# A change to a kernel

A Trainium2 kernel in raw Bass for eight cores. Each change is traced through the code before it is run; then its result is given, and at the end why.

## The inputs

From the reference program:

~~~python
kernel_name = 'mk_macaron_d1_jaxref_1024_852b52'
def setup_inputs(seed: int = 0):
    np.random.seed(seed)
    _w = jnp.asarray
    def _L0_attn_setup():
        import jax, jax.numpy as jnp
        import numpy as np
        N_HEAD = 16
        LATENT = 32
        def _rotate_half(x):
            xe = x[..., ::2]
            xo = x[..., 1::2]
            return jnp.stack((-xo, xe), axis=-1).reshape(x.shape)
        def _rope_tables(T, latent_dim, dtype):
            inv_freq = 1.0 / 10000.0 ** (jnp.arange(0, latent_dim, 2, dtype=jnp.float32) / latent_dim)
            t = jnp.arange(T, dtype=jnp.float32)
            freqs = jnp.outer(t, inv_freq)
            cos = jnp.repeat(jnp.cos(freqs), 2, axis=-1)[:, :latent_dim]
            sin = jnp.repeat(jnp.sin(freqs), 2, axis=-1)[:, :latent_dim]
            return (cos.astype(dtype), sin.astype(dtype))
        key = jax.random.key(seed)
        ks = jax.random.split(key, 14)
        C = 1024
        hd = C // N_HEAD
        L = LATENT
        s = 0.02
        return {'x': jax.random.normal(ks[0], (4, 2048, C), jnp.float32), 'c_attn_w': jax.random.normal(ks[1], (3 * C, C), jnp.float32) * s, 'c_attn_b': jnp.zeros((3 * C,), jnp.float32), 'q2l_w': jax.random.normal(ks[2], (L, hd), jnp.float32) * s, 'q2l_b': jnp.zeros((L,), jnp.float32), 'kv2l_w': jax.random.normal(ks[3], (L, hd), jnp.float32) * s, 'kv2l_b': jnp.zeros((L,), jnp.float32), 'l2o_w': jax.random.normal(ks[4], (hd, L), jnp.float32) * s, 'l2o_b': jnp.zeros((hd,), jnp.float32), 'wqk_w': jax.random.normal(ks[5], (L, L), jnp.float32) * s, 'wqk_b': jnp.zeros((L,), jnp.float32), 'cproj_w': jax.random.normal(ks[6], (C, C), jnp.float32) * s, 'cproj_b': jnp.zeros((C,), jnp.float32)}
    _L0_attn_in = _L0_attn_setup()
    def _L0_ffn_setup():
        import jax, jax.numpy as jnp
        import numpy as np
        R = 64
        key = jax.random.key(seed)
        k1, k2, k3 = jax.random.split(key, 3)
        B, S, D_IN, D_OUT = (8, 4096, 1024, 1024)
        x = jax.random.normal(k1, (B, S, D_IN), dtype=jnp.float32)
        weight = jax.random.normal(k2, (D_OUT, D_IN), dtype=jnp.float32) * (1.0 / np.sqrt(D_IN))
        disha = jax.random.normal(k3, (R, D_OUT), dtype=jnp.float32) * 0.01
        return {'x': x, 'weight': weight, 'disha': disha}
    _L0_ffn_in = _L0_ffn_setup()
    _d = {
        "L0_attn_x": _L0_attn_in["x"],
        "L0_attn_c_attn_w": _L0_attn_in["c_attn_w"],
        "L0_attn_c_attn_b": _L0_attn_in["c_attn_b"],
        "L0_attn_q2l_w": _L0_attn_in["q2l_w"],
        "L0_attn_q2l_b": _L0_attn_in["q2l_b"],
        "L0_attn_kv2l_w": _L0_attn_in["kv2l_w"],
        "L0_attn_kv2l_b": _L0_attn_in["kv2l_b"],
        "L0_attn_l2o_w": _L0_attn_in["l2o_w"],
        "L0_attn_l2o_b": _L0_attn_in["l2o_b"],
        "L0_attn_wqk_w": _L0_attn_in["wqk_w"],
        "L0_attn_wqk_b": _L0_attn_in["wqk_b"],
        "L0_attn_cproj_w": _L0_attn_in["cproj_w"],
        "L0_attn_cproj_b": _L0_attn_in["cproj_b"],
        "L0_ffn_weight": _L0_ffn_in["weight"],
        "L0_ffn_disha": _L0_ffn_in["disha"],
    }
    _x0 = _d["L0_attn_x"]
    _d["L0_attn_x"] = jax.random.normal(jax.random.fold_in(jax.random.key(seed), 1), (32, 2048, 1024), dtype=_x0.dtype)
    del _x0
    return _d
~~~

## The kernel

This version passes the check below. Parts that the changes do not touch are left out, as marked.

~~~python
import math
import numpy as np
import ml_dtypes
import contextlib
import concourse.bass as bass
import concourse.mybir as mybir
from concourse.bass_utils import run_bass_kernel_spmd
F32 = mybir.dt.float32
BF16 = mybir.dt.bfloat16
AF = mybir.ActivationFunctionType
ALU = mybir.AluOpType
AX = mybir.AxisListType
BF = ml_dtypes.bfloat16
N_CORES = 8
D = 1024
LAT = 32
T = 512
NXA = 6
NXC = 5
NX = NXA + NXC
NKV = 5
ISQL = 1.0 / math.sqrt(LAT)
EPS = 1e-5
class Counts:
    def __init__(self, known=None):
        self.known = known
        self.total = {}
        self.marks = {}
        self.seen = {}
        self.sems = {}
    def up(self, sem, key, by=1):
        self.total[sem] = self.total.get(sem, 0) + by
        self.marks[sem, key] = self.total[sem]
        return self.sems[sem], by
    def at(self, sem, key):
        return 1 if self.known is None else self.known.marks[sem, key]
    def wait_ge(self, eng, who, sem, key):
        v = self.at(sem, key)
        if self.known is not None and self.seen.get((who, sem), 0) < v:
            self.seen[who, sem] = v
            eng.wait_ge(self.sems[sem], v)
def _host_consts(seq):
    a = np.arange(0, LAT, 2, dtype=np.float32) / np.float32(LAT)
    inv = (np.float32(1.0) / (np.float32(10000.0) ** a)).astype(np.float32)
    t = np.arange(seq, dtype=np.float32)
    freqs = np.outer(t, inv).astype(np.float32)
    cos = np.repeat(np.cos(freqs), 2, axis=1)[:, :LAT]
    sin = np.repeat(np.sin(freqs), 2, axis=1)[:, :LAT]
    sgn = np.where(np.arange(LAT) % 2 == 0, 1.0, -1.0).astype(np.float32)
    cos4 = np.ascontiguousarray(np.tile(cos.T, (4, 1)))
    sin4 = np.ascontiguousarray(np.tile((sin * sgn[None, :]).T, (4, 1)))
    causal = (np.arange(128)[:, None] <= np.arange(128)[None, :]).astype(np.float32)
    ident = np.eye(128, dtype=np.float32)
    swap = ident[np.arange(128) ^ 1]
    headsum = np.zeros((128, 32), np.float32)
    for r in range(4):
        headsum[32 * r:32 * r + 32, r] = 1.0
    pick = np.zeros((128, 128), np.float32)
    pick[0] = 1.0
    pick[32] = 1.0
    consts = np.concatenate([causal, ident, swap, np.ones((128, 128), np.float32), pick, headsum], axis=1)
    return dict(cos4=cos4.astype(BF), sin4=sin4.astype(BF), consts=consts.astype(BF))
SEMS = (["pe_done", "dve_done", "act_done", "pool_done", "const_in", "small_in", "disha_in",
         "cpb_in", "rope_in", "xt_in"]
        + ["me_in%d" % i for i in range(8)] + ["w_in%d" % i for i in range(12)] + ["cp_in"]
        + ["xin%d" % i for i in range(NX)] + ["out%d" % i for i in range(NX)])
def build_program(bpc, seq):
    counted = Counts()
    _lay_down(bpc, seq, counted)
    final = Counts(counted)
    return _lay_down(bpc, seq, final)
def _ahead(n, ns):
    o = [("F1", 0, 0), ("F1", 0, 1), ("st2", 0), ("F1", 1, 0), ("F1", 1, 1),
         ("ap2", 0), ("st2", 1), ("F1", 2, 0), ("T2", 0), ("F1", 2, 1), ("ap2", 1),
         ("st2", 2), ("F1", 3, 0), ("T2", 1), ("F1", 3, 1), ("ap2", 2), ("st2", 3)]
    if n == 0:
        o += [("T2", 2), ("ap2", 3), ("T2", 3)]
        for m in range(0, 8, 2):
            o += [("QK", m), ("QK", m + 1), ("fold", 8 + m // 2), ("R", m), ("R", m + 1)] + ([("NQ",)] if m == 4 else [])
        o += [("V", 0), ("V", 1), ("NK",), ("V", 2), ("MB",), ("V", 3)]
        for m, k in enumerate([k for k in o if k[0] == "F1"]):
            o.insert(o.index(k) + 1, ("fold", m))
    else:
        o += [("V", 0), ("T2", 2), ("ap2", 3), ("V", 1), ("T2", 3)]
        o += [("QK", 0), ("QK", 1), ("R", 0), ("R", 1), ("QK", 2), ("QK", 3), ("R", 2), ("R", 3), ("QK", 4), ("QK", 5),
              ("R", 4), ("R", 5), ("NQ",), ("QK", 6), ("QK", 7), ("R", 6), ("R", 7), ("V", 2), ("V", 3),
              ("NK",), ("MB",)]
    o = [(k[0], n) + k[1:] for k in o]
    if n == 0:
        o = [("st1", 0, j) for j in range(4)] + o + [("st1", 1, j) for j in range(4) if ns > 1]
    elif n + 1 < ns:
        for j, before in enumerate([("QK", n, 2), ("QK", n, 4), ("QK", n, 6), ("V", n, 2)]):
            o.insert(o.index(before), ("st1", n + 1, j))
    return o
def _behind(n):
    o = [("CP", 0, 0), ("CP", 0, 1), ("st3", 0), ("CP", 1, 0), ("CP", 1, 1), ("ap3", 0), ("st3", 1),
         ("CP", 2, 0), ("T3", 0), ("CP", 2, 1), ("ap3", 1), ("st3", 2), ("F2", 0, 0), ("T3", 1), ("F2", 0, 1),
         ("CP", 3, 0), ("CP", 3, 1), ("ap3", 2), ("st3", 3), ("F2", 1, 0), ("T3", 2), ("F2", 1, 1), ("ap3", 3),
         ("F2", 2, 0), ("T3", 3), ("F2", 2, 1), ("F2", 3, 0), ("F2", 3, 1)]
    return [(k[0], n) + k[1:] for k in o]
TENSOR = {"F1": 8, "QK": 8, "V": 8, "F2": 8, "CP": 5, "R": 3, "T2": 4, "T3": 4, "NQ": 1, "NK": 1, "CF": 3, "CE": 12}
VECTOR = {"st1": 6, "st2": 6, "st3": 6, "ap2": 3, "ap3": 3, "F1": 3, "QK": 6, "V": 3, "CP": 3, "F2": 3,
          "NQ": 3, "NK": 4, "MB": 2, "CF": 3, "CE": 6}
PARTS = {"F1": 4, "QK": 4, "V": 4, "F2": 4, "CP": 2}
def _last(n):
    o = []
    for j in range(4):
        o += [("CP", n, j, 0), ("CP", n, j, 1)] + ([("ap3", n, j - 1)] if j else []) + [("st3", n, j)]
        o += [("T3", n, 0)] if j == 2 else []
    o += [("F2", n, 0, 0), ("T3", n, 1), ("F2", n, 0, 1), ("ap3", n, 3)]
    for j in range(1, 4):
        o += [("F2", n, j, 0)] + ([("T3", n, j + 1)] if j < 3 else []) + [("F2", n, j, 1)]
    return o
def _project():
    return [("CF", 0, g, h) for g in range(4) for h in range(2)] + [("CE", 0, 0), ("CE", 0, 1)]
def _split(o):
    out = []
    for k in o:
        n = PARTS.get(k[0], 1)
        out += [("part", k, p, n) for p in range(n - 1)] + [k]
    return out
def _tensor(k):
    u = k[1] if k[0] == "part" else k
    return TENSOR.get(u[0], 0) / PARTS.get(u[0], 1)
def _vector(k):
    return VECTOR.get(k[0], 0)
def _cost(k):
    return _tensor(k) + 0.5 * _vector(k)
# ... lines 129 to 141 left out
def _behind_of(s, nt, ns):
    if s == ns:
        return [ns - 1]
    if nt < 3:
        return [s - 1] if s >= 1 else []
    t = s % nt
    late = [] if t == 0 else [s - 2, s - 1] if t == nt - 1 else [s - 2]
    return [n for n in late if n >= 0]
def _plan(s, bpc, seq):
    nt = seq // T
    ns = bpc * nt
    def nchunks(m):
        return 4 * (m % nt) + 4
# ... lines 155 to 158 left out
    if s < 0:
        return fill
    held = [("mask", s - 1, 4 * nchunks(s - 1) - 1), ("PV", s - 1, 4 * nchunks(s - 1) - 1), ("end", s - 1, 3)]
    if s == ns:
        return held + [("rinv", s - 1, 3), ("ymul", s - 1, 3)] + fill
# ... lines 164 to 171 left out
    def take(upto, tensor=999, vector=999):
        nonlocal done, i
        while i < len(fill) and done + _cost(fill[i]) / 2 <= upto and tensor > 0 and vector > 0:
            done += _cost(fill[i])
            tensor -= _tensor(fill[i])
            vector -= _vector(fill[i])
            o.append(fill[i])
            i += 1
# ... lines 180 to 183 left out
    for c in range(4 * n):
# ... lines 185 to 192 left out
        if c > 0:
# ... lines 194 to 198 left out
            if c % n == 2 and c > n:
                o.append(("ymul", s, c // n - 1))
        o += [("mask", s, c)] if c + 1 < 4 * n else []
        take(upto)
    return o + fill[i:]
def _lay_down(bpc, seq, K):
    NT = seq // T
    NS = bpc * NT
    NSUB = 4 * NS
    nc = bass.Bass("TRN2", target_bir_lowering=False)
    def dram(name, shape, dt=F32, kind="ExternalInput"):
        return nc.dram_tensor(name, shape, dt, kind=kind).ap()
# ... lines 211 to 218 left out
    NSM = 256 + 192 + 256 + 48 + 8
# ... lines 220 to 225 left out
    def sb(name, shape, dt):
        return st.enter_context(nc.sbuf_tensor(name, shape, dt))
# ... lines 228 to 244 left out
    PT = sb("PT", [128, 3 * 4 * T], BF16)
# ... lines 246 to 270 left out
    PS = st.enter_context(nc.psum_tensor("PS", [128, 4096], F32))
    PSB = PS.bitcast(BF16)
    causal, ident, swap = consts[:, 0:128], consts[:, 128:256], consts[:, 256:384]
    ones, pick, headsum = consts[:, 384:512], consts[:, 512:640], consts[:, 640:672]
    ROPE = ((smalls[:, 0:128], smalls[:, 128:256]), (ident, swap))
# ... lines 276 to 284 left out
    y4 = y_sb.ap().rearrange("p (b g t) -> p b g t", b=3, g=4)
    PT4 = PT.ap().rearrange("p (b r t) -> p b r t", b=3, r=4)
    disha = lnT2.bitcast(F32)
    PS3 = PS.ap().rearrange("p (b w) -> p b w", b=8)
# ... lines 289 to 306 left out
    def bank(i, hi=512):
        return PS[:, 512 * i:512 * i + hi]
    def xa(i, lo=0, hi=1024):
        s = i % NXA
        return x_sb[:, 1024 * s + lo:1024 * s + hi]
    def xc(i, lo=0, hi=1024):
        s = NXA + i % NXC
        return x_sb[:, 1024 * s + lo:1024 * s + hi]
    for s in SEMS:
        K.sems[s] = st.enter_context(nc.semaphore(s))
    plan = [k for s in range(-1, NS + 1) for k in _plan(s, bpc, seq)]
    CHUNKS = [(k[1], k[2]) for k in plan if k[0] == "PV"]
    chunk_no = {k: i for i, k in enumerate(CHUNKS)}
    APPLY = [k for k in plan if k[0] in ("ap2", "ap3")]
    apply_no = {k: i for i, k in enumerate(APPLY)}
    def nchunk(n):
        return 4 * (n % NT) + 4
    step_of = {k: s for s in range(-1, NS + 1) for k in _plan(s, bpc, seq)}
    last_s = {k[1]: k for k in plan if k[0] in ("S", "SA", "SB")}
    def copier(what, n):
        s = step_of[what, n, 0]
        return ("act", "act_done") if s < 0 or s >= NS or s % NT < 2 else ("dve", "dve_done")
    def emptied(k):
        if k[0] in ("T2", "T3"):
            return copier(k[0], k[1])[1], ("ev",) + k
        return "act_done" if k[0] == "R" else "dve_done", ("ev",) + k
    UNITS = [k for k in plan if k[0] in ("F1", "T2", "CP", "T3", "QK", "R", "NQ", "NK", "MB", "V", "F2", "CF", "CE")]
    unit_no = {k: i for i, k in enumerate(UNITS)}
    def dense(k):
        return 6 + unit_no[k] % 2
    def sync_prog(sy):
        def part(i):
            n, j = divmod(i, 4)
            b, t = divmod(n, NT)
            return b, slice(T * t + 128 * j, T * t + 128 * j + 128)
        def load_x(i):
            b, rows = part(i)
            sy.dma_start(out=xa(i), in_=d_x[b, rows, :]).then_inc(*K.up("xin%d" % (i % NXA), i, 16))
        def load_rope(n):
            t = n % NT
            for dst, src in ((cos_sb, d_cos4), (sin_sb, d_sin4)):
                sy.dma_start(out=dst[:], in_=src[:, T * t:T * t + T]).then_inc(*K.up("rope_in", n, 16))
# ... lines 349 to 361 left out
        for i in range(4, min(NXA, NSUB)):
            K.wait_ge(sy, "sync", "dve_done", ("me", i - 3))
            load_x(i)
        K.wait_ge(sy, "sync", "pe_done", ("fold", 0))
        sy.dma_start(out=cpb[0:1, 0:1024], in_=d_cpb).then_inc(*K.up("cpb_in", 0, 16))
        def keep_x1(i):
            K.wait_ge(sy, "sync", "dve_done", ("ev", "F1", i // 4, i % 4, 1))
            sy.dma_start(out=x1_d[i], in_=xa(i)).then_inc(*K.up("out%d" % (i % NXA), i, 16))
        def next_x(i):
            if i + NXA < NSUB:
                K.wait_ge(sy, "sync", "out%d" % (i % NXA), i)
                K.wait_ge(sy, "sync", "dve_done", ("ap2", i // 4, i % 4))
                load_x(i + NXA)
        def load_x1(i):
            s = NXA + i % NXC
            if i >= NXC:
                K.wait_ge(sy, "sync", "out%d" % s, i - NXC)
            else:
                K.wait_ge(sy, "sync", "dve_done", ("me", min(7, s - 3)))
            K.wait_ge(sy, "sync", "out%d" % (i % NXA), i)
            sy.dma_start(out=xc(i), in_=x1_d[i]).then_inc(*K.up("xin%d" % s, i, 16))
        def store(i):
            b, rows = part(i)
            K.wait_ge(sy, "sync", "dve_done", ("ev", "F2", i // 4, i % 4, 1))
            sy.dma_start(out=d_out[b, rows, :], in_=xc(i)).then_inc(*K.up("out%d" % (NXA + i % NXC), i, 16))
        for k in plan:
            if k[0] == "F1" and k[3] == 1:
                keep_x1(4 * k[1] + k[2])
            elif k[0] == "ap2":
                i = 4 * k[1] + k[2]
                next_x(i)
                if i < NXC:
                    load_x1(i)
            elif k[0] == "F2" and k[3] == 1:
                i = 4 * k[1] + k[2]
                if 0 < i and i - 1 + NXC < NSUB:
                    load_x1(i - 1 + NXC)
                store(i)
            elif k[0] == "QK" and k[2] == 7 and k[1] + 1 < NS:
                K.wait_ge(sy, "sync", "dve_done", ("ev", "QK", k[1], 7))
                load_rope(k[1] + 1)
        for j in range(min(NXC, NSUB)):
            K.marks["out%d" % (NXA + j), "last"] = K.total["out%d" % (NXA + j)]
            K.wait_ge(sy, "sync", "out%d" % (NXA + j), "last")
    def pool_prog(pool):
        pool.memset(mhalf[:], -0.5).then_inc(*K.up("pool_done", "const"))
        pool.memset(phalf[:], 0.5).then_inc(*K.up("pool_done", "const"))
        def load_xT(n):
            b, t = divmod(n, NT)
            if n > 0:
                K.wait_ge(pool, "pool", "pe_done", ("F1", n - 1, 3, 1))
            for h in range(2):
                pool.dma_start(out=xT3[:, 4 * h:4 * h + 4, :],
                               in_=d_xT[b, 512 * h:512 * h + 512, T * t:T * t + T].rearrange(
                                   "(d p) t -> p d t", p=128)).then_inc(*K.up("xt_in", n, 16))
        def rstd(what, n, j):
            i = 4 * (int(what[2]) - 1) + j
            f = 4.0 if what == "st1" else 1.0
            K.wait_ge(pool, "pool", "dve_done", (what, n, j))
            pool.tensor_scalar(vv[:, i:i + 1], mv[:, 2 * i + 1:2 * i + 2], f, f * EPS, ALU.mult,
                               ALU.add).then_inc(*K.up("pool_done", ("vv", what, n, j)))
            K.wait_ge(pool, "pool", "pool_done", ("vv", what, n, j))
            pool.tensor_tensor(rs[:, i:i + 1], vv[:, i:i + 1], mhalf[:], ALU.pow).then_inc(
                *K.up("pool_done", ("rs", what, n, j)))
        def square(n, m):
            K.wait_ge(pool, "pool", "act_done", ("ev", "R", n, m))
            if m >= 4:
                K.wait_ge(pool, "pool", "pe_done", ("NQ", n))
            elif n > 0:
                K.wait_ge(pool, "pool", "pe_done", ("NK", n - 1))
            src = qk_dst(n, m)
            pool.tensor_tensor(sq_sb[:, T * (m % 4):T * (m % 4) + T], src, src, ALU.mult).then_inc(
                *K.up("pool_done", ("sq", n, m)))
        def bound(n):
            K.wait_ge(pool, "pool", "dve_done", ("ev", "MB", n))
            pool.tensor_tensor(mroot[:], mx[:], phalf[:], ALU.pow).then_inc(*K.up("pool_done", ("mroot", n)))
            K.wait_ge(pool, "pool", "pool_done", ("mroot", n))
            if n >= 2:
                K.wait_ge(pool, "pool", "act_done", ("exp", n - 2, 4 * nchunk(n - 2) - 1))
            pool.tensor_scalar(bexp[:, 4 * (n % 2):4 * (n % 2) + 4], mroot[:], -1.0, None,
                               ALU.mult).then_inc(*K.up("pool_done", ("bexp", n)))
        def load_slab(k):
            src = d_wattn[128 * k:128 * k + 128, :] if k < 24 else d_cpT[128 * (k - 24):128 * (k - 24) + 128, :]
            pool.dma_start(out=slab(k), in_=src).then_inc(
                *K.up("w_in%d" % (k // 2) if k < 24 else "cp_in", ("slab", k // 2), 16))
        load_xT(0)
        K.wait_ge(pool, "pool", "me_in5", 0)
        for k in range(24):
            load_slab(k)
        for k in plan:
            if k[0] in ("st1", "st2", "st3"):
                rstd(*k)
            elif k == ("fold", 0, 8):
                for i in range(24, 32):
                    load_slab(i)
            elif k[0] == "R":
                square(*k[1:])
            elif k[0] == "MB":
                bound(k[1])
            elif k[0] == "F1" and k[2:] == (3, 1) and k[1] + 1 < NS:
                load_xT(k[1] + 1)
    def parts_of(what):
        return {"S": (0, 4), "SA": (0, 2), "SB": (2, 4)}[what]
    def exp_of(what, n, i):
        half = what == "SA" and ("SA", n, i) in step_of
        return "act_done", ("expA" if half else "exp", n, i)
    def qk_dst(n, m):
        if m < 4:
            return q_sb[:, 2048 * (n % 2) + T * m:2048 * (n % 2) + T * m + T]
        return k_sb[:, 2048 * (n % NKV) + T * (m - 4):2048 * (n % NKV) + T * (m - 4) + T]
    def pe_prog(pe):
        def share(k, p, n):
            return range(8 * p // n, 8 * (p + 1) // n), start_unit(k) if p == 0 else dense(k)
        def start_unit(k):
            u = unit_no[k]
            if u >= 2:
                K.wait_ge(pe, "pe", *emptied(UNITS[u - 2]))
            return dense(k)
        def f1(n, j, h, p=3, of=4):
            ds, bk = share(("F1", n, j, h), p, of)
            K.wait_ge(pe, "pe", "xt_in", n)
            for d in ds:
                if n == 0:
                    K.wait_ge(pe, "pe", "dve_done", ("me", d))
                mm = pe.matmul(bank(bk), xT3[:, d, 128 * j:128 * j + 128],
                               me_w[:, 1024 * d + 512 * h:1024 * d + 512 * h + 512],
                               start=(d == 0), stop=(d == 7))
            if p == of - 1:
                mm.then_inc(*K.up("pe_done", ("F1", n, j, h)))
        def turn(what, n, j):
            bk = start_unit((what, n, j))
            ap = ("ap" + what[1], n, j)
            p = apply_no[ap] % 2
            K.wait_ge(pe, "pe", "dve_done", ap)
            for d in range(8):
                mm = pe.transpose(PSB4[:, bk, d, :], ln_sb[:, 1024 * p + 128 * d:1024 * p + 128 * d + 128], ident)
            mm.then_inc(*K.up("pe_done", (what, n, j)))
        def qk(n, m, p=3, of=4):
            ds, bk = share(("QK", n, m), p, of)
            for j in range(4):
                K.wait_ge(pe, "pe", *emptied(("T2", n, j)))
            if n == 0:
                K.wait_ge(pe, "pe", "act_done", ("fold", m))
            for d in ds:
                mm = pe.matmul(bank(bk), wqk_w[:, 1024 * d + 128 * m:1024 * d + 128 * m + 128],
                               lnT2_3[:, d, :], start=(d == 0), stop=(d == 7))
            if p == of - 1:
                mm.then_inc(*K.up("pe_done", ("QK", n, m)))
        def rope(n, m):
            bk = start_unit(("R", n, m))
            K.wait_ge(pe, "pe", "dve_done", ("ev", "QK", n, m))
            for i, src in enumerate((u_sb, w_sb)):
                mm = pe.matmul(bank(bk), ROPE[m // 4][i], src[:, T * (m % 2):T * (m % 2) + T],
                               start=(i == 0), stop=(i == 1))
            mm.then_inc(*K.up("pe_done", ("R", n, m)))
        def norms(what, n):
            bk = start_unit((what, n))
            K.wait_ge(pe, "pe", "pool_done", ("sq", n, 3 if what == "NQ" else 7))
            for g in range(4):
                mm = pe.matmul(PS[32 * g:32 * g + 32, 512 * bk:512 * bk + 512], headsum,
                               sq_sb[:, T * g:T * g + T], start=True, stop=True, tile_position=(0, 32 * g))
            mm.then_inc(*K.up("pe_done", (what, n)))
        def spread(n):
            bk = start_unit(("MB", n))
            K.wait_ge(pe, "pe", "dve_done", ("diag", n))
            pe.matmul(bank(bk, 128), ones, diag[:], start=True, stop=True).then_inc(*K.up("pe_done", ("MB", n)))
        def value(n, j, p=3, of=4):
            ds, bk = share(("V", n, j), p, of)
            K.wait_ge(pe, "pe", *emptied(("T2", n, j)))
            if n == 0:
                K.wait_ge(pe, "pe", "act_done", ("fold", 11))
            for d in ds:
                mm = pe.matmul(bank(bk), lnT2_3[:, d, 128 * j:128 * j + 128], wv_w[:, 512 * d:512 * d + 512],
                               start=(d == 0), stop=(d == 7))
            if p == of - 1:
                mm.then_inc(*K.up("pe_done", ("V", n, j)))
        def project(n, j, h, p=1, of=2):
            gs, bk = ((0, 1) if p == 0 else (2, 3)), start_unit(("CP", n, j, h)) if p == 0 else dense(("CP", n, j, h))
            K.wait_ge(pe, "pe", "dve_done", ("y", n, 3))
            if p == 0:
                pe.matmul(bank(bk), pick[0:64, :], c_eff[:, 512 * h:512 * h + 512], start=True, stop=False)
            for g in gs:
                mm = pe.matmul(bank(bk), y4[:, n % 3, g, 128 * j:128 * j + 128],
                               cp_w[:, 1024 * g + 512 * h:1024 * g + 512 * h + 512], start=False, stop=(g == 3))
            if p == of - 1:
                mm.then_inc(*K.up("pe_done", ("CP", n, j, h)))
        def f2(n, j, h, p=3, of=4):
            ds, bk = share(("F2", n, j, h), p, of)
            K.wait_ge(pe, "pe", *emptied(("T3", n, j)))
            for d in ds:
                mm = pe.matmul(bank(bk), lnT3_4[:, j % 2, d, :],
                               me_w[:, 1024 * d + 512 * h:1024 * d + 512 * h + 512],
                               start=(d == 0), stop=(d == 7))
            if p == of - 1:
                mm.then_inc(*K.up("pe_done", ("F2", n, j, h)))
        def scores(what, n, i):
            t = n % NT
            g, c = divmod(i, nchunk(n))
            off = max(0, 128 * (c - 4 * t))
            kt = (n - t + c // 4) % NKV
            e = chunk_no[n, i]
            if i == 0:
                K.wait_ge(pe, "pe", "act_done", ("ev", "R", n, 7))
            if e > 0:
                K.wait_ge(pe, "pe", *exp_of(what, *CHUNKS[e - 1]))
            for r in range(*parts_of(what)):
                mm = pe.matmul(PS[:, 512 * r + off:512 * r + 512],
                               k_sb[32 * r:32 * r + 32, 2048 * kt + T * g + 128 * (c % 4):
                                    2048 * kt + T * g + 128 * (c % 4) + 128],
                               q_sb[32 * r:32 * r + 32, 2048 * (n % 2) + T * g + off:2048 * (n % 2) + T * g + T],
                               start=True, stop=True, tile_position=(32 * r, 0))
            mm.then_inc(*K.up("pe_done", (what, n, i)))
        def values(n, i):
            t = n % NT
            g, c = divmod(i, nchunk(n))
            off = max(0, 128 * (c - 4 * t))
            kt = (n - t + c // 4) % NKV
            e = chunk_no[n, i]
            if c >= 4 * t:
                K.wait_ge(pe, "pe", "dve_done", ("mask", n, i))
                K.wait_ge(pe, "pe", "dve_done", ("ev", "V", n, c - 4 * t))
            else:
                K.wait_ge(pe, "pe", "act_done", ("exp", n, i))
            if c == 0 and e > 0:
                b = CHUNKS[e - 1]
                K.wait_ge(pe, "pe", "act_done", ("ln", b[0], b[1] // nchunk(b[0])))
                K.wait_ge(pe, "pe", "dve_done", ("yraw", b[0], b[1] // nchunk(b[0])))
            first, last = c == 0, c == nchunk(n) - 1
            for r in range(4):
                pe.matmul(PS[32 * r:32 * r + 32, 2048 + off:2560],
                          v_sb[:, 2048 * kt + 512 * (c % 4) + 128 * g + 32 * r:
                               2048 * kt + 512 * (c % 4) + 128 * g + 32 * r + 32],
                          PT4[:, e % 3, r, off:], start=first, stop=last, tile_position=(0, 32 * r))
            for r in range(4):
                mm = pe.matmul(PS[32 * r:32 * r + 32, 2560 + off:3072], ones[:, 0:32], PT4[:, e % 3, r, off:],
                               start=first, stop=last, tile_position=(0, 32 * r))
            mm.then_inc(*K.up("pe_done", ("PV", n, i)))
        def fold(f):
            bk = 2 + 2 * (f % 2)
            K.wait_ge(pe, "pe", "w_in%d" % f, ("slab", f))
            if f >= 2:
                K.wait_ge(pe, "pe", "act_done", ("fold", f - 2))
            else:
                K.wait_ge(pe, "pe", "dve_done", "biases")
            for k in (2 * f, 2 * f + 1):
                for c in range(8):
                    mm = pe.matmul(PS[:, 512 * (bk + k % 2) + 64 * c:512 * (bk + k % 2) + 64 * c + 64],
                                   slab(k)[:, 128 * c:128 * c + 128], bd_q if k < 8 else bd_kv, start=True, stop=True)
            mm.then_inc(*K.up("pe_done", ("fold", f)))
        def fold_cp(n, g, h):
            bk = start_unit(("CF", n, g, h))
            K.wait_ge(pe, "pe", "cp_in", ("slab", 15))
            for o in range(2):
                mm = pe.matmul(PS[64 * o:64 * o + 64, 512 * bk:512 * bk + 512], bd_l2o,
                               slab(24 + 2 * g + o)[:, 512 * h:512 * h + 512], start=True, stop=True,
                               tile_position=(0, 64 * o))
            mm.then_inc(*K.up("pe_done", ("CF", n, g, h)))
        def const_row(n, h):
            bk = start_unit(("CE", n, h))
            row = PS[0:1, 512 * bk:512 * bk + 512]
            for k in range(8):
                pe.matmul(row, l2ob8[:, k:k + 1], slab(24 + k)[:, 512 * h:512 * h + 512], start=(k == 0), stop=False)
            for g in range(4):
                K.wait_ge(pe, "pe", "dve_done", ("ev", "CF", n, g, h))
                mm = pe.matmul(row, bv4[:, g:g + 1], cp_w[:, 1024 * g + 512 * h:1024 * g + 512 * h + 512],
                               start=False, stop=(g == 3))
            mm.then_inc(*K.up("pe_done", ("CE", n, h)))
        DENSE = {"F1": f1, "QK": qk, "V": value, "F2": f2, "CP": project}
        K.wait_ge(pe, "pe", "const_in", 0)
        for c in range(8):
            K.wait_ge(pe, "pe", "act_done", ("mecast", c))
            for h in range(2):
                mm = pe.matmul(bank(h), ones, me_w[:, 1024 * c + 512 * h:1024 * c + 512 * h + 512],
# ... lines 635 to 640 left out
        for k in plan:
# ... lines 642 to 649 left out
            elif k[0] in ("T2", "T3"):
                turn(*k)
            elif k[0] == "QK":
                qk(*k[1:])
            elif k[0] == "R":
                rope(*k[1:])
            elif k[0] in ("NQ", "NK"):
                norms(*k)
            elif k[0] == "MB":
# ... lines 659 to 663 left out
            elif k[0] == "F2":
                f2(*k[1:])
            elif k[0] == "fold":
                fold(k[2])
            elif k[0] == "CF":
                fold_cp(*k[1:])
            elif k[0] == "CE":
                const_row(*k[1:])
    def turn_copy(eng, who, what, n, j):
        bk = dense((what, n, j))
        K.wait_ge(eng, who, "pe_done", (what, n, j))
        if what == "T2":
            if n > 0:
                K.wait_ge(eng, who, "pe_done", ("QK", n - 1, 7))
                K.wait_ge(eng, who, "pe_done", ("V", n - 1, 3))
            dst = lnT2_3[:, :, 128 * j:128 * j + 128]
# ... lines 680 to 685 left out
        if who == "act":
            eng.activation(dst, PSB4[:, bk, :, :], AF.Copy).then_inc(*K.up("act_done", ("ev", what, n, j)))
        else:
            eng.tensor_copy(dst, PSB4[:, bk, :, :]).then_inc(*K.up("dve_done", ("ev", what, n, j)))
    def fold_dst(f):
        if f < 8:
            return wqk3[:, :, 128 * f:128 * f + 128].rearrange("p d (o w) -> p o d w", o=2)
        return wv3[:, :, 128 * (f - 8):128 * (f - 8) + 128].rearrange("p d (o w) -> p o d w", o=2)
    def fold_src(f):
        bk = 2 + 2 * (f % 2)
        return PS3[:, bk:bk + 2, :].rearrange("p o (d w) -> p o d w", d=8)
    def dve_prog(dve):
# ... lines 698 to 717 left out
        def apply(what, n, j):
            i = 4 * n + j
            col = 4 * (int(what[2]) - 1) + j
            a = apply_no[what, n, j]
            K.wait_ge(dve, "dve", "pool_done", ("rs", "st" + what[2], n, j))
            if a >= 2:
                b = APPLY[a - 2]
                K.wait_ge(dve, "dve", "pe_done", ("T" + b[0][2], b[1], b[2]))
            dve.tensor_scalar(ln_sb[:, 1024 * (a % 2):1024 * (a % 2) + 1024], (xc if what == "ap3" else xa)(i), mv[:, 2 * col:2 * col + 1],
                              rs[:, col:col + 1], ALU.subtract, ALU.mult).then_inc(*K.up("dve_done", (what, n, j)))
        def f1_add(n, j, h):
            i = 4 * n + j
            k = ("F1", n, j, h)
            K.wait_ge(dve, "dve", "pe_done", k)
            K.wait_ge(dve, "dve", "pool_done", ("rs", "st1", n, j))
            x = xa(i, 512 * h, 512 * h + 512)
            dve.scalar_tensor_tensor(x, bank(dense(k)), rs[:, j:j + 1], x, ALU.mult, ALU.add).then_inc(
                *K.up("dve_done", ("ev",) + k))
        def cp_add(n, j, h):
            k = ("CP", n, j, h)
            K.wait_ge(dve, "dve", "pe_done", k)
            i = 4 * n + j
            K.wait_ge(dve, "dve", "xin%d" % (NXA + i % NXC), i)
            x = xc(i, 512 * h, 512 * h + 512)
            dve.tensor_tensor(x, bank(dense(k)), x, ALU.add).then_inc(*K.up("dve_done", ("ev",) + k))
        def f2_add(n, j, h):
            k = ("F2", n, j, h)
            K.wait_ge(dve, "dve", "pe_done", k)
            K.wait_ge(dve, "dve", "dve_done", ("ap3", n, j))
            x = xc(4 * n + j, 512 * h, 512 * h + 512)
            dve.scalar_tensor_tensor(x, bank(dense(k)), 0.5, x, ALU.mult, ALU.add).then_inc(
                *K.up("dve_done", ("ev",) + k))
        def rotate(n, m):
            k = ("QK", n, m)
            p = T * (m % 2)
            K.wait_ge(dve, "dve", "pe_done", k)
            K.wait_ge(dve, "dve", "rope_in", n)
            if m >= 2:
                K.wait_ge(dve, "dve", "pe_done", ("R", n, m - 2))
            elif n > 0:
                K.wait_ge(dve, "dve", "pe_done", ("R", n - 1, m + 6))
            for dst, tab in ((u_sb, cos_sb), (w_sb, sin_sb)):
                dve.scalar_tensor_tensor(dst[:, p:p + T], bank(dense(k)), bqk[:, m:m + 1], tab[:],
                                         ALU.add, ALU.mult).then_inc(*K.up("dve_done", ("ev",) + k))
        def norm_max(what, n):
            k = (what, n)
            K.wait_ge(dve, "dve", "pe_done", k)
            if n > 0:
                K.wait_ge(dve, "dve", "dve_done", ("diag", n - 1))
            dve.reduce_max((nq if what == "NQ" else nk)[:], bank(dense(k)), axis=AX.X).then_inc(
                *K.up("dve_done", ("ev",) + k))
            if what == "NK":
                K.wait_ge(dve, "dve", "dve_done", ("ev",) + k)
                if n % NT == 0:
                    dve.tensor_scalar(kmax[:], nk[:], 1e-15, None, ALU.max).then_inc(*K.up("dve_done", ("kmax", n)))
                else:
                    dve.tensor_tensor(kmax[:], kmax[:], nk[:], ALU.max).then_inc(*K.up("dve_done", ("kmax", n)))
                K.wait_ge(dve, "dve", "dve_done", ("kmax", n))
                dve.scalar_tensor_tensor(prod[:], nq[:], 1e-15, kmax[:], ALU.max, ALU.mult).then_inc(
                    *K.up("dve_done", ("prod", n)))
                if n > 0:
                    K.wait_ge(dve, "dve", "pe_done", ("MB", n - 1))
                K.wait_ge(dve, "dve", "dve_done", ("prod", n))
                dve.tensor_scalar(diag[:], ident, prod[:, 0:1], None, ALU.mult).then_inc(
                    *K.up("dve_done", ("diag", n)))
        def head_max(n):
            k = ("MB", n)
            K.wait_ge(dve, "dve", "pe_done", k)
            if n > 0:
                K.wait_ge(dve, "dve", "pool_done", ("mroot", n - 1))
            src = bank(dense(k), 128).rearrange("p (g w) -> p g w", g=4)[:, :, 0:4]
            dve.reduce_max(mx[:], src, axis=AX.X).then_inc(*K.up("dve_done", ("ev",) + k))
        def value_copy(n, j):
            k = ("V", n, j)
            K.wait_ge(dve, "dve", "pe_done", k)
            if n >= 2:
                K.wait_ge(dve, "dve", "pe_done", ("PV", n - 2, 4 * nchunk(n - 2) - 1))
            dst = v_sb[:, 2048 * (n % NKV) + 512 * j:2048 * (n % NKV) + 512 * j + 512]
            dve.tensor_copy(dst, bank(dense(k))).then_inc(*K.up("dve_done", ("ev",) + k))
        def mask(n, i):
            c = i % nchunk(n) - 4 * (n % NT)
            if c >= 0:
                e = chunk_no[n, i]
                sq = PT4[:, e % 3, :, 128 * c:128 * c + 128]
                K.wait_ge(dve, "dve", "act_done", ("exp", n, i))
                dve.tensor_tensor(sq, sq, causal.unsqueeze(1).to_broadcast([128, 4, 128]), ALU.mult).then_inc(
                    *K.up("dve_done", ("mask", n, i)))
        def y_copy(n, g):
            K.wait_ge(dve, "dve", "pe_done", ("PV", n, (g + 1) * nchunk(n) - 1))
            K.wait_ge(dve, "dve", "dve_done", ("y", n, g - 1) if g else ("y", n - 1, 3) if n else "smalls")
            dve.tensor_copy(yraw[:], bank(4)).then_inc(*K.up("dve_done", ("yraw", n, g)))
        def y_scale(n, g):
            K.wait_ge(dve, "dve", "act_done", ("rinv", n, g))
            K.wait_ge(dve, "dve", "dve_done", ("yraw", n, g))
            if n >= 3:
                K.wait_ge(dve, "dve", "pe_done", ("CP", n - 3, 3, 1))
            dve.tensor_tensor(y4[:, n % 3, g, :], yraw[:], r_sb[:], ALU.mult).then_inc(
                *K.up("dve_done", ("y", n, g)))
        def fold_cp(n, g, h):
            k = ("CF", n, g, h)
            K.wait_ge(dve, "dve", "pe_done", k)
            dve.tensor_copy(cp_w[:, 1024 * g + 512 * h:1024 * g + 512 * h + 512], bank(dense(k))).then_inc(
                *K.up("dve_done", ("ev",) + k))
        def const_row(n, h):
            k = ("CE", n, h)
            K.wait_ge(dve, "dve", "pe_done", k)
            K.wait_ge(dve, "dve", "cpb_in", 0)
            row = cpb[0:1, 512 * h:512 * h + 512]
            hi = c_eff[0:1, 512 * h:512 * h + 512]
            dve.tensor_tensor(row, PS[0:1, 512 * dense(k):512 * dense(k) + 512], row, ALU.add).then_inc(
                *K.up("dve_done", ("ev",) + k))
            K.wait_ge(dve, "dve", "dve_done", ("ev",) + k)
            dve.tensor_copy(hi, row).then_inc(*K.up("dve_done", ("chi", h)))
            K.wait_ge(dve, "dve", "dve_done", ("chi", h))
            dve.tensor_tensor(c_eff[32:33, 512 * h:512 * h + 512], row, hi, ALU.subtract).then_inc(
                *K.up("dve_done", ("clo", h)))
        K.wait_ge(dve, "dve", "disha_in", 0)
        for c in range(8):
            K.wait_ge(dve, "dve", "me_in%d" % c, 0)
            m = x_sb[:, 1024 * (3 + c):1024 * (4 + c)]
            dve.tensor_tensor(m, m, disha[:, 0:1024], ALU.add).then_inc(*K.up("dve_done", ("mesum", c)))
        K.wait_ge(dve, "dve", "small_in", 0)
        dve.tensor_copy(smalls[:, 0:512], yraw[:]).then_inc(*K.up("dve_done", "smalls"))
        dve.tensor_copy(smalls[:, 512:NSM], r_sb[:, 0:NSM - 512]).then_inc(*K.up("dve_done", "smalls"))
        dve.tensor_scalar(wqkb[:], bias3[:, 2:3], ISQL, None, ALU.mult).then_inc(*K.up("dve_done", "wqkb"))
        dve.memset(c_eff[:], 0.0).then_inc(*K.up("dve_done", "czero"))
        K.wait_ge(dve, "dve", "pe_done", "biases")
        for r in range(4):
            row = slice(32 * r, 32 * r + 32)
            dve.tensor_scalar(bqk[row, 0:4], PS[row, 1024 + r:1024 + 16:4], bias3[row, 0:1], None,
                              ALU.add).then_inc(*K.up("dve_done", "biases"))
            dve.tensor_scalar(bqk[row, 4:8], PS[row, 1536 + 16 + r:1536 + 32:4], bias3[row, 1:2], None,
                              ALU.add).then_inc(*K.up("dve_done", "biases"))
            dve.tensor_scalar(bv4[row, :], PS[row, 1536 + 32 + r:1536 + 48:4], bias3[row, 1:2], None,
                              ALU.add).then_inc(*K.up("dve_done", "biases"))
        K.wait_ge(dve, "dve", "pe_done", "mesum")
        for c in range(8):
            m = x_sb[:, 1024 * (3 + c):1024 * (4 + c)]
            K.wait_ge(dve, "dve", "act_done", ("mecast", c))
            dve.scalar_tensor_tensor(me_w[:, 1024 * c:1024 * c + 1024], PS[:, 0:1024], -1.0 / D, m,
                                     ALU.mult, ALU.add).then_inc(*K.up("dve_done", ("me", c)))
        for k in plan:
            if k[0] in ("st1", "st2", "st3"):
                stats(*k)
            elif k[0] in ("ap2", "ap3"):
                apply(*k)
            elif k[0] == "F1":
                f1_add(*k[1:])
            elif k[0] in ("T2", "T3"):
                if copier(*k[0:2])[0] == "dve":
                    turn_copy(dve, "dve", *k)
            elif k[0] == "QK":
                rotate(*k[1:])
            elif k[0] in ("NQ", "NK"):
                norm_max(*k)
            elif k[0] == "MB":
                head_max(k[1])
            elif k[0] == "V":
                value_copy(*k[1:])
            elif k[0] == "CP":
                cp_add(*k[1:])
            elif k[0] == "F2":
                f2_add(*k[1:])
            elif k[0] == "mask":
                mask(*k[1:])
            elif k[0] == "end":
                y_copy(*k[1:])
            elif k[0] == "ymul":
                y_scale(*k[1:])
            elif k[0] == "CF":
                fold_cp(*k[1:])
            elif k[0] == "CE":
                const_row(*k[1:])
    def act_prog(act):
        def probs(what, n, i):
            t = n % NT
            g, c = divmod(i, nchunk(n))
            off = max(0, 128 * (c - 4 * t))
            e = chunk_no[n, i]
            K.wait_ge(act, "act", "pe_done", (what, n, i))
            if i == 0:
                K.wait_ge(act, "act", "pool_done", ("bexp", n))
            if e >= 3:
                K.wait_ge(act, "act", "pe_done", ("PV",) + CHUNKS[e - 3])
            b = 4 * (n % 2) + g
            lo, hi = parts_of(what)
            act.activation(PT4[:, e % 3, lo:hi, off:], PS3[:, lo:hi, off:], AF.Exp, bias=bexp[:, b:b + 1]).then_inc(
                *K.up("act_done", ("expA" if what == "SA" else "exp", n, i)))
        def logarithm(n, g):
            K.wait_ge(act, "act", "pe_done", ("PV", n, (g + 1) * nchunk(n) - 1))
            K.wait_ge(act, "act", "dve_done", ("y", n, g - 1) if g else ("y", n - 1, 3) if n else "smalls")
            act.activation(r_sb[:], bank(5), AF.Ln).then_inc(*K.up("act_done", ("ln", n, g)))
        def inverse(n, g):
            K.wait_ge(act, "act", "act_done", ("ln", n, g))
            act.activation(r_sb[:], r_sb[:], AF.Exp, scale=-1.0).then_inc(*K.up("act_done", ("rinv", n, g)))
        def keep(n, m):
            k = ("R", n, m)
            K.wait_ge(act, "act", "pe_done", k)
            if n >= 2:
                K.wait_ge(act, "act", "pe_done", last_s[n - 2])
            if m < 4:
                act.activation(qk_dst(n, m), bank(dense(k)), AF.Identity, bias=wqkb[:, 0:1], scale=ISQL).then_inc(
                    *K.up("act_done", ("ev",) + k))
            else:
                act.activation(qk_dst(n, m), bank(dense(k)), AF.Copy).then_inc(*K.up("act_done", ("ev",) + k))
        def fold(f):
            K.wait_ge(act, "act", "pe_done", ("fold", f))
            act.activation(fold_dst(f), fold_src(f), AF.Copy).then_inc(*K.up("act_done", ("fold", f)))
        for c in range(8):
            K.wait_ge(act, "act", "dve_done", ("mesum", c))
            act.activation(me_w[:, 1024 * c:1024 * c + 1024], x_sb[:, 1024 * (3 + c):1024 * (4 + c)],
                           AF.Copy).then_inc(*K.up("act_done", ("mecast", c)))
        for k in plan:
            if k[0] in ("S", "SA", "SB"):
# ... lines 932 to 939 left out
            elif k[0] == "rinv":
                inverse(*k[1:])
            elif k[0] == "fold":
                fold(k[2])
    with nc.Block() as blk:
        blk.sync(sync_prog)
# ... lines 946 to 951 left out
def _prep_shared(inputs, seq):
    f = lambda k: np.asarray(inputs["L0_" + k], dtype=np.float32)
    q2l, kv2l, l2o, wqk = f("attn_q2l_w"), f("attn_kv2l_w"), f("attn_l2o_w"), f("attn_wqk_w")
    def blocks(m, k):
        out = np.zeros((m.shape[0] * k, m.shape[1] * k), np.float32)
        for i in range(k):
            out[m.shape[0] * i:m.shape[0] * (i + 1), m.shape[1] * i:m.shape[1] * (i + 1)] = m
        return out
    def rows(m):
        out = np.zeros((128, m.shape[1]), np.float32)
        out[0:m.shape[0]] = m
        return out
    wq = blocks(np.ascontiguousarray(wqk.T), 4)
    smalls = np.concatenate([
        wq, wq[np.arange(128) ^ 1], blocks(q2l.T, 2), blocks(kv2l.T, 2), blocks(l2o, 2),
        rows(np.tile(q2l.T, (1, 4))), rows(np.tile(kv2l.T, (1, 4))),
        rows(f("attn_c_attn_b").reshape(48, 64).T),
        np.tile(f("attn_l2o_b"), 16).reshape(8, 128).T], axis=1)
    bias3 = np.stack([np.tile(f("attn_q2l_b"), 4), np.tile(f("attn_kv2l_b"), 4),
                      np.tile(f("attn_wqk_b"), 4)], axis=1)
# ... lines 972 to 995 left out
def kernel(**inputs):
    return run(inputs, bpc=4, seq=2048, n_cores=8)
~~~

## The check

Each version is built for the chip and then run in the instruction-level simulator with its race detector on. The run must end, and the outputs must be finite and agree with the reference within bounds. A version can fail by a data race, a semaphore race, a deadlock, NaN or inf, wrong values, a read of memory that it has not written, or a refusal by the build. The simulator fills memory that was never written with NaN and refuses most reads of bytes that still belong to an earlier tile.

## Change 1, to the kernel above

~~~diff
--- before.py
+++ after.py
@@ -76,14 +76,14 @@
     if n == 0:
         o += [("T2", 2), ("ap2", 3), ("T2", 3)]
         for m in range(0, 8, 2):
-            o += [("QK", m), ("QK", m + 1), ("fold", 8 + m // 2), ("R", m), ("R", m + 1)] + ([("NQ",)] if m == 4 else [])
+            o += [("QK", m), ("QK", m + 1), ("fold", 8 + m // 2)] + ([("NQ",)] if m == 4 else []) + [("R", m), ("R", m + 1)]
         o += [("V", 0), ("V", 1), ("NK",), ("V", 2), ("MB",), ("V", 3)]
         for m, k in enumerate([k for k in o if k[0] == "F1"]):
             o.insert(o.index(k) + 1, ("fold", m))
     else:
         o += [("V", 0), ("T2", 2), ("ap2", 3), ("V", 1), ("T2", 3)]
         o += [("QK", 0), ("QK", 1), ("R", 0), ("R", 1), ("QK", 2), ("QK", 3), ("R", 2), ("R", 3), ("QK", 4), ("QK", 5),
-              ("R", 4), ("R", 5), ("NQ",), ("QK", 6), ("QK", 7), ("R", 6), ("R", 7), ("V", 2), ("V", 3),
+              ("NQ",), ("R", 4), ("R", 5), ("QK", 6), ("QK", 7), ("R", 6), ("R", 7), ("V", 2), ("V", 3),
               ("NK",), ("MB",)]
     o = [(k[0], n) + k[1:] for k in o]
     if n == 0:
@@ -423,6 +423,14 @@
             K.wait_ge(pool, "pool", "pool_done", ("vv", what, n, j))
             pool.tensor_tensor(rs[:, i:i + 1], vv[:, i:i + 1], mhalf[:], ALU.pow).then_inc(
                 *K.up("pool_done", ("rs", what, n, j)))
+        def mask(n, i):
+            c = i % nchunk(n) - 4 * (n % NT)
+            if c >= 0:
+                e = chunk_no[n, i]
+                sq = PT4[:, e % 3, :, 128 * c:128 * c + 128]
+                K.wait_ge(pool, "pool", "act_done", ("exp", n, i))
+                pool.tensor_tensor(sq, sq, causal.unsqueeze(1).to_broadcast([128, 4, 128]), ALU.mult).then_inc(
+                    *K.up("pool_done", ("mask", n, i)))
         def square(n, m):
             K.wait_ge(pool, "pool", "act_done", ("ev", "R", n, m))
             if m >= 4:
@@ -451,6 +459,8 @@
         for k in plan:
             if k[0] in ("st1", "st2", "st3"):
                 rstd(*k)
+            elif k[0] == "mask":
+                mask(*k[1:])
             elif k == ("fold", 0, 8):
                 for i in range(24, 32):
                     load_slab(i)
@@ -578,7 +588,7 @@
             kt = (n - t + c // 4) % NKV
             e = chunk_no[n, i]
             if c >= 4 * t:
-                K.wait_ge(pe, "pe", "dve_done", ("mask", n, i))
+                K.wait_ge(pe, "pe", "pool_done", ("mask", n, i))
                 K.wait_ge(pe, "pe", "dve_done", ("ev", "V", n, c - 4 * t))
             else:
                 K.wait_ge(pe, "pe", "act_done", ("exp", n, i))
@@ -794,14 +804,6 @@
                 K.wait_ge(dve, "dve", "pe_done", ("PV", n - 2, 4 * nchunk(n - 2) - 1))
             dst = v_sb[:, 2048 * (n % NKV) + 512 * j:2048 * (n % NKV) + 512 * j + 512]
             dve.tensor_copy(dst, bank(dense(k))).then_inc(*K.up("dve_done", ("ev",) + k))
-        def mask(n, i):
-            c = i % nchunk(n) - 4 * (n % NT)
-            if c >= 0:
-                e = chunk_no[n, i]
-                sq = PT4[:, e % 3, :, 128 * c:128 * c + 128]
-                K.wait_ge(dve, "dve", "act_done", ("exp", n, i))
-                dve.tensor_tensor(sq, sq, causal.unsqueeze(1).to_broadcast([128, 4, 128]), ALU.mult).then_inc(
-                    *K.up("dve_done", ("mask", n, i)))
         def y_copy(n, g):
             K.wait_ge(dve, "dve", "pe_done", ("PV", n, (g + 1) * nchunk(n) - 1))
             K.wait_ge(dve, "dve", "dve_done", ("y", n, g - 1) if g else ("y", n - 1, 3) if n else "smalls")
@@ -878,8 +880,6 @@
                 cp_add(*k[1:])
             elif k[0] == "F2":
                 f2_add(*k[1:])
-            elif k[0] == "mask":
-                mask(*k[1:])
             elif k[0] == "end":
                 y_copy(*k[1:])
             elif k[0] == "ymul":
~~~

### Trace

1. Hunks in order.
 - `_ahead`, n == 0: for m == 4, `("NQ",)` moves from after R4, R5 to before them. This touches unit numbers, banks 6/7 and `sq_sb`.
 - `_ahead`, n > 0: the same move, giving QK4, QK5, NQ, R4, R5.
 - `pool_prog`: gains `mask`, an in-place `tensor_tensor` on `PT4` that increments `pool_done`.
 - Pool plan loop: dispatches `"mask"`.
 - `values`: the PE wait changes from `dve_done` to `pool_done`, same key.
 - `dve_prog`: loses `mask` and its dispatch, and with them its wait on `act_done ("exp", n, i)`.

2. Does NQ still follow its data? `norms` waits `pool_done ("sq", n, 3)`. Square 3 runs on Pool at plan key R3. For n == 0, R3 is emitted in the m == 2 pass. For n > 0, R2, R3 stand before QK4. So sq0..3 come first, and `square` for m >= 4 waits `pe_done ("NQ", n)`, whose key now comes earlier still. sq4 cannot overwrite slot 0 before NQ has read it.

3. Banks after the move. Take QK4 as unit 100: QK4 bank 6, QK5 bank 7, NQ bank 6, R4 bank 7, R5 bank 6, QK6 bank 7 (units of a woven list in between only shift the parity). `start_unit` waits for `emptied(UNITS[u - 2])`: NQ on QK4's rotate, R4 on QK5's rotate, R5 on NQ's `reduce_max`, QK6 on the ACT copy of R4. UNITS is rebuilt from the plan, so the numbers follow the move. `rotate` increments twice under one key, and the last mark is the one kept.

4. Could the NQ move close a cycle? DVE order is QK4, QK5, NQ, QK6. QK4's rotate waits `pe_done` R2, QK5's waits R3, and QK6's waits R4. The PE's NQ needs QK4 rotated and sq3; R4 needs QK4 and QK5 rotated. Every edge points backward in plan order. `_weave` is left out, but it is given the same set of keys.

5. Could Pool now block the others? Mask (n, i) waits for exp (n, i), which needs the PE's scores, `bexp` of tile n (Pool key MB, a step earlier) and PV of chunk e-3. The plan puts mask at the same place that DVE used: inside the chunk loop for c + 1 < 4n, and first in `held` for the last one. What PE, DVE or ACT needs from Pool at an earlier plan key is ahead of this mask in Pool's queue. `bound(n)` waits for the last exp of n-2, also earlier. `load_xT` waits for F1 of its own key. No forward edge appears; part of ACT's dispatch is left out.

6. Are PT slots guarded? Slot e % 3 runs 0, 1, 2, then 0 at e = 3. Pool waits for `"exp"`, whose mark is set by the second half when SA/SB are used and covers the first half too, since ACT is strict FIFO. The PE waits for `pool_done` of the mask, and through it for exp, so columns outside the diagonal block are covered too. ACT's exp for e = 3 waits `pe_done` PV of e = 0, after mask 0. A middle trip, e = 7 in slot 1, waits for PV of 4; the last trip has the same form.

7. Do the keys exist? Pool records the mark when `i % nchunk(n) - 4 * (n % NT) >= 0`, and PE asks when `c >= 4 * t`: the same condition. For t = 1, nchunk is 8 and chunks 4..7 of each group match. `PT4`, `causal`, `chunk_no` and `nchunk` belong to the enclosing function.

8. Does Pool read `causal` before it is loaded? Pool has no wait on `const_in`. The PE's first line waits `K.wait_ge(pe, "pe", "const_in", 0)`; scores follow it, ACT waits for scores, Pool waits for ACT's exp. The chain orders the load before the read.

9. Operand legality. `PT` and the consts are SBUF. The Trainium skill's GPSIMD page bars PSUM access only and allows elementwise `tensor_tensor`; each core works on its own 16 partitions. Source and destination share partitions, and the bytes came from ACT behind a semaphore wait, so that page's warning on consecutive Pool instructions reading another core's partitions is not met. Port sharing with DVE costs time only.

10. What did the removed DVE wait cover? `y_scale` has its own wait on `rinv`; `value_copy`, `rotate` and `y_copy` wait for PE. None of the printed DVE operations overwrites bytes that ACT's exp reads. `stats` and part of `turn_copy` are left out.

11. What did the PE's old DVE wait cover? V rows keep `("ev", "V", ...)`, banks 4 and 5 keep `ln` and `yraw`, and CP keeps `("y", n, 3)`. `c_eff`'s last write `clo` has no direct wait. What covers it is a PE wait, before CP, on a DVE count that comes after `clo`. The exact place of CE is left out, so this remains a small doubt.

12. Weighing: the riskiest new access is Pool's in-place write of `PT4`. It is closed by Pool's exp wait, the PE's `pool_done ("mask", n, i)` wait and ACT's PV e-3 wait. No fault follows from the printed lines, so the forecast is a pass.

Verdict before the run: it passes the check (chance of passing: 88 in 100).

### Result

The version passed the check. It also gave the right result on a Trainium2 chip.

## Why change 1 passed

A near version deadlocked:

~~~text
DeadlockException: Deadlock detected!
simulate(): machine quiescent with 5 timeline(s) still parked — deadlock:
  Core 0: PE waits for PL, PL waits for PE.
  Core 0: PE is stuck at I-7770 (EventSemaphore, just before kernel.py:601): pool_done (Sem103) is 206 and must be >= 208. PL I-22159 (TensorTensor, kernel.py:441) would add 1, but comes 1 instruction after I-22158, where PL is stuck; 595 more instructions would add to it.
  Core 0: PL is stuck at I-22158 (EventSemaphore, just before kernel.py:441): pe_done (Sem100) is 519 and must be >= 526. PE I-7778 (Matmult, kernel.py:606) would add 1, but comes 8 instructions after I-7770, where PE is stuck; 1728 more instructions would add to it.
[cut]
~~~

From that version to this one:

~~~diff
--- before.py
+++ after.py
@@ -77,5 +77,5 @@
         o += [("T2", 2), ("ap2", 3), ("T2", 3)]
         for m in range(0, 8, 2):
-            o += [("QK", m), ("QK", m + 1), ("fold", 8 + m // 2), ("R", m), ("R", m + 1)] + ([("NQ",)] if m == 4 else [])
+            o += [("QK", m), ("QK", m + 1), ("fold", 8 + m // 2)] + ([("NQ",)] if m == 4 else []) + [("R", m), ("R", m + 1)]
         o += [("V", 0), ("V", 1), ("NK",), ("V", 2), ("MB",), ("V", 3)]
         for m, k in enumerate([k for k in o if k[0] == "F1"]):
@@ -84,5 +84,5 @@
         o += [("V", 0), ("T2", 2), ("ap2", 3), ("V", 1), ("T2", 3)]
         o += [("QK", 0), ("QK", 1), ("R", 0), ("R", 1), ("QK", 2), ("QK", 3), ("R", 2), ("R", 3), ("QK", 4), ("QK", 5),
-              ("R", 4), ("R", 5), ("NQ",), ("QK", 6), ("QK", 7), ("R", 6), ("R", 7), ("V", 2), ("V", 3),
+              ("NQ",), ("R", 4), ("R", 5), ("QK", 6), ("QK", 7), ("R", 6), ("R", 7), ("V", 2), ("V", 3),
               ("NK",), ("MB",)]
     o = [(k[0], n) + k[1:] for k in o]
~~~

The riskiest place is Pool's in-order queue, which now carries both `square` and `mask`. `square` with `m >= 4` waits on `K.wait_ge(pool, "pool", "pe_done", ("NQ", n))`, and it runs at key R.

In the near version the key order was R4, R5, NQ, so R4's square waited for a later key. When a diagonal chunk's mask and PV are woven between R4 and NQ, a cycle closes: Pool holds at square 4 for NQ, the mask stands behind it, and PE stands at that chunk's `values` before NQ.

The message shows this. PE needs `pool_done` 208 and has 206; the parked TensorTensor (line 441 is `square`'s, and square 4 is the first that waits for NQ) would give 207 and the mask behind it, likely, 208. Pool needs `pe_done` 526 and has 519, so NQ is seven increments away. I-7778, eight instructions on, fits the eighth matmul of one PV.

Now `("NQ",)` precedes `("R", 4)` in both branches, so the square's wait points backward. From Pool, NQ itself needs only sq0 to sq3, whose R keys come earlier. In the kernel before the change the mask ran on DVE, so a Pool held at square 4 did not hold up PV. The rule, that a wait on a later key of an in-order queue can close a cycle, comes from the code and the message.

The trace in hindsight. The forecast was right, but the deciding edge was never tested as a deadlock. Step 2 quoted `square`'s NQ wait only for overwriting. Its "whose key now comes earlier still" is false for squares 4 and 5: NQ stood after R4 and R5 before the change, so for them it was a later key and has only now become an earlier one.

Step 4 follows PE and DVE edges. Step 5 asks the right question, and its "No forward edge appears" is true of this version, but its list of waits omits `square`'s, the one that the move of NQ turns round. Step 3's "only shift the parity" is too strong: a unit woven in between also changes which unit `UNITS[u - 2]` names, so the waits listed there hold only where nothing is woven in.

Steps 4 and 5 rest partly on `_weave`, `_plan` and ACT dispatch, which are left out in whole or in part. The pass settles step 11's `c_eff` doubt for this run.

To carry over. When an operation moves to an in-order engine's queue, list every wait already ahead of it there and check that each one's producer comes, in the shared plan, before any work that needs the moved operation; here that covers `square`'s wait on NQ.
